# A change to a kernel

A Trainium2 kernel in raw Bass. Each change is traced through the code before it is run; then its result is given, and at the end why.

## The inputs

From the reference program:

~~~python
kernel_name = 'mk_perceiver_d1_seqx_r4_7c4dc3'
~~~

The reference program's inputs, by name, type and shape:

~~~text
x: float32 [1, 128, 256]
ctx_1024: float32 [1, 12544, 256]
L0_xattn_Wq: float32 [256, 256]
L0_xattn_bq: float32 [256]
L0_xattn_Wk: float32 [256, 256]
L0_xattn_bk: float32 [256]
L0_xattn_Wv: float32 [256, 256]
L0_xattn_bv: float32 [256]
L0_attn_w_ln1: float32 [256]
L0_attn_w_ln2: float32 [256]
L0_attn_W_qkvz: float32 [256, 3072]
L0_attn_W_ba: float32 [256, 16]
L0_attn_conv_w: float32 [2048, 4]
L0_attn_dt_bias: float32 [8]
L0_attn_A_log: float32 [8]
L0_attn_gate_norm_w: float32 [128]
L0_attn_W_out: float32 [1024, 256]
L0_attn_W_router: float32 [256, 8]
L0_attn_W_gate_e: float32 [8, 256, 128]
L0_attn_W_up_e: float32 [8, 256, 128]
L0_attn_W_down_e: float32 [8, 128, 256]
L0_ffn_rw1: float32 [256, 1024]
L0_ffn_rb1: float32 [1024]
L0_ffn_rw2: float32 [1024, 8]
L0_ffn_rb2: float32 [8]
L0_ffn_W1: float32 [8, 256, 1024]
L0_ffn_b1: float32 [8, 1024]
L0_ffn_W2: float32 [8, 1024, 256]
L0_ffn_b2: float32 [8, 256]
~~~

## The kernel

This version passes the check below. Parts that the changes do not touch are left out, as marked.

~~~python
from contextlib import ExitStack
import concourse.bass as bass
from concourse import mybir
P = 128
T = 128
D = 256
DC = D // P
S = 12544
GT = 7
NG = S // P // GT
RING = 4
GK = GT * P
HALF = GK // 2
SPLIT = HALF
POOL_SPLIT = 2 * P
HK, HV = 4, 8
KEY, VAL = HK * P, HV * P
CONV = 2 * KEY + VAL
NCH = CONV // P
E = 8
FF = 1024
FC = FF // P
SLOTS = 4
LEVELS = 7
CHANNELS = (1, 0, 2, 3)
Z_GAPS = {2: 2, 3: 3}
Q_LEVELS = (2, 3, 4, 5)
HIDDEN_BANKS = ((3, 4), (5, 6), (0, 7))
LN_EPS, RMS_EPS = 1e-5, 1e-6
NORM = 1.0 / 16.0
F32 = mybir.dt.float32
F32R = mybir.dt.float32r
U32 = mybir.dt.uint32
ALU = mybir.AluOpType
ACT = mybir.ActivationFunctionType
AX = mybir.AxisListType.X
def columns(sizes):
    at, out = 0, {}
    for name, n in sizes:
        out[name] = (at, at + n)
        at += n
    return out, at
EARLY, EARLY_N = columns([
# ... lines 44 to 48 left out
LEVELS_N = P // 2 + P * (LEVELS - 1)
EARLY_CUTS = (0, EARLY["wq"][0], EARLY["wv"][0], EARLY_N)
LATE, LATE_USED = columns([
    ("qkvz", DC * (CONV + VAL)), ("ba", DC * 2 * HV), ("out", HV * D), ("gate", DC * E * P),
    ("up", DC * E * P), ("down", E * D), ("router", DC * E), ("rw1", DC * FF), ("rw2", FC * E)])
EXPERT_N = DC * FF + FC * D
LATE_PARTS = 10
FIRST_PARTS = 5
W_SLOTS = 2
PART_N = -(-LATE_USED // LATE_PARTS)
LATE_N = PART_N * LATE_PARTS
# ... lines 60 to 62 left out
def perceiver(nc, early, levels, late, experts, ctx, ctx_T, bv, b2, out):
    with ExitStack() as stack:
        def sb(name, cols, dt=F32, rows=P):
            return stack.enter_context(nc.sbuf_tensor(name, [rows, cols], dt))
        def sem(name):
            return stack.enter_context(nc.semaphore(name))
        E_sb = sb("early_sb", EARLY_N)
        with ExitStack() as overlay:
            overlay.enter_context(nc.sbuf_tensor("first_parts", [P, FIRST_PARTS * PART_N], F32))
            T_parts = [overlay.enter_context(nc.sbuf_tensor(f"ctxT_{part}", [P, 2 * DC * SPLIT], F32R)) for part in ("hi", "lo")]
            G_parts = [overlay.enter_context(nc.sbuf_tensor(f"G_{part}", [P, D], F32R)) for part in ("hi", "lo")]
        W_sb = sb("late_sb", LATE_N + W_SLOTS * EXPERT_N)
        with ExitStack() as overlay:
            w2_hi, h_hi = [overlay.enter_context(nc.sbuf_tensor(name, [P, cols], F32R)) for name, cols in
                           (("w2_hi", 2 * FC * D), ("h_hi", 2 * FF))]
        R1 = sb("ring", RING * GT * D)
        def parts(overlay, name, cols):
            return [overlay.enter_context(nc.sbuf_tensor(f"{name}_{part}", [P, cols], F32R)) for part in ("hi", "lo")]
# ... lines 81 to 83 left out
        with ExitStack() as overlay:
            PT = parts(overlay, "probsT", GK)
        with ExitStack() as overlay:
            w2_lo, h_lo = [overlay.enter_context(nc.sbuf_tensor(name, [P, cols], F32R)) for name, cols in
# ... lines 88 to 93 left out
        psum = stack.enter_context(nc.psum_tensor("psum", [P, 8, 512], F32))
        bank = [psum[:, i, :] for i in range(8)]
        def early_at(name):
            a, b = EARLY[name]
            return E_sb[:, a:b]
        def late_at(name, **kw):
            a, b = LATE[name]
            return W_sb[:, a:b].rearrange("p (c n) -> p c n", **kw)
# ... lines 102 to 109 left out
        conv_w = early_at("conv_w").rearrange("p (c j) -> p c j", j=4)
# ... lines 111 to 113 left out
        w_qkvz = late_at("qkvz", c=DC)
# ... lines 115 to 126 left out
        G = R2[:, 4096:4096 + D]
# ... lines 128 to 131 left out
        AW = R1[:, 0:2048].rearrange("p (h a t) -> p h a t", h=HV, a=2)
        DT = R1[:, 2048:3072].rearrange("p (h t) -> p h t", h=HV)
# ... lines 134 to 136 left out
        XL = [R1[:, 4096:5120], R2[:, 6144:7168], R1[:, 4096:5120], R2[:, 6144:7168]]
        AL = [R1[:, 6144:7168], R2[:, 0:1024], R2[:, 2048:3072]]
        X = XL[3].rearrange("p (h t) -> p h t", h=HV)
        Bv = R1[:, 6144:7168].rearrange("p (h t) -> p h t", h=HV)
        qkvT = R2[:, 0:2048].rearrange("p (c t) -> p c t", c=NCH)
        squares = R2[:, 2048:3072].rearrange("p (c t) -> p c t", c=2 * HK)
        zs = R2[:, 3072:4096].rearrange("p (h t) -> p h t", h=HV)
        Z = R2[:, 6144:7168].rearrange("p (h t) -> p h t", h=HV)
        core = R2[:, 7168:8192].rearrange("p (h t) -> p h t", h=HV)
        rawv = core
        tap = gstrict
# ... lines 148 to 157 left out
        xT = sb("xT", D)
        QT = R2[:, 6784:7040]
        OT = R2[:, 7040:7296]
        scratch = R2[:, 7680:7936]
        hh = sb("hh", D)
        O = sb("O", D)
# ... lines 164 to 173 left out
        topi = sb("topi", 8, U32)
        def s_(name, a=0, b=None):
            lo, hi = smalls[name]
            return sm[:, lo + a:(hi if b is None else lo + b)]
# ... lines 178 to 194 left out
        w2_in = [sem(f"w2_in{r}") for r in range(SLOTS)]
        def half(t, c):
            return t[:, c * P:(c + 1) * P]
        def columns_at(t, b, shift, z):
            t = t[:, 512 * b:512 * b + 512]
            if shift == 0:
                return t.rearrange("p (f z i) -> p f z i", f=2, z=2)[:, :, z, :]
            return t.rearrange("p (z i f) -> p z f i", f=2, z=2)[:, z, :, :]
        def gram_at(k, other):
            o = bank[2][:, k * P:(k + 1) * P] if other else bank[1 if k < 2 else 7][:, k % 2 * P:(k % 2 + 1) * P]
            return o
        def state_columns(lv, b, z):
            return columns_at(XL[(lv - 1) // 2], b, (lv - 1) % 2, z)
        def pair_columns(lv, b):
            return columns_at(AL[(lv - 1) // 2], b, (lv - 1) % 2, 1)
        def next_columns(lv, b, z):
            return XL[lv // 2][:, 512 * b:512 * b + 512].rearrange("p (c f z i) -> p z f i c", c=2, f=2, z=2)[:, z, :, :, :]
        def low_order(t, b):
            return t[:, 512 * b:512 * b + 512].rearrange("p (l h m) -> p h m l", l=8, h=4)
        def middle_order(t, b):
            return t[:, 512 * b:512 * b + 512].rearrange("p (l h z) -> p h z l", l=32, h=4)
        def high_order(t, b):
            return t[:, 512 * b:512 * b + 512].rearrange("p (t h) -> p h t", h=4)
        def split(t):
            return t.rearrange("p f (i c) -> p f i c", c=2)
        def slot_full(e):
            return e // SLOTS * 16 + 16
        def slot_w1(e):
            return slots[e % SLOTS][:, 0:DC * FF].rearrange("p (c n) -> p c n", c=DC)
        def slot_w2(e):
            return slots[e % SLOTS][:, DC * FF:EXPERT_N].rearrange("p (c n) -> p c n", c=FC)
        def hidden_bank(e, b):
            return bank[HIDDEN_BANKS[e % 3][b]]
        block = stack.enter_context(nc.Block())
        @block.sync
        def _(sp):
            def early_part(i, done):
                at = slice(EARLY_CUTS[i], EARLY_CUTS[i + 1])
                sp.dma_start(E_sb[:, at], early[:, at]).then_inc(s[done], 16)
            early_part(0, "early_in")
            early_part(1, "wqk_in")
            sp.dma_start(bv_sb[:, :], bv).then_inc(s["rows_in"], 16)
            sp.dma_start(b2_sb[:, :], b2).then_inc(s["rows_in"], 16)
            ctx_g = ctx.rearrange("(p g t) d -> p g (t d)", p=P, g=NG)
            R1g = R1[:, :].rearrange("p (r n) -> p r n", r=RING)
            def group(g, r):
                sp.dma_start(R1g[:, r, :], ctx_g[:, g, :]).then_inc(ctx_in[r], 16)
            def part(i, done):
                sp.dma_start(W_sb[:, bass.ts(i, PART_N)], late[i, :, :]).then_inc(s[done], 16)
            def group_T(g, r):
                sp.dma_start(ringT[:, r].rearrange("p c k -> p (c k)"), ctx_T[g, :, :]).then_inc(ctxT_in[r], 16)
            def expert_w1(e):
                at = slice(0, DC * FF)
                sp.dma_start(slots[e % SLOTS][:, at], experts[e, :, at]).then_inc(w1_in[e % SLOTS], 16)
            def expert_w2(e):
                at = slice(DC * FF, EXPERT_N)
                sp.dma_start(slots[e % SLOTS][:, at], experts[e, :, at]).then_inc(w2_in[e % SLOTS], 16)
            def next_T(g, r):
                sp.wait_ge(s["scores_ready"], g + 1)
                group_T(g + RING, r)
            def next_N(g, r):
                sp.wait_ge(s["ctx_lo"], g + 1)
                group(g + RING, r)
            group_T(0, 0)
# ... lines 259 to 300 left out
            def ctx_lo_parts(g, r):
                pool.wait_ge(s["ctx_hi"], g + 1)
                nc.gpsimd.tensor_tensor(ctxNv[1][:, r % 2], ring[:, r], ctxNv[0][:, r % 2], ALU.subtract).then_inc(s["ctx_lo"], 1)
            def ctxT_lo_parts(g, r):
                pool.wait_ge(s["T_hi"], g - 2)
                nc.gpsimd.tensor_tensor(Tv[1][:, r % 2, :, 0:POOL_SPLIT], ringT[:, r, :, 0:POOL_SPLIT], Tv[0][:, r % 2, :, 0:POOL_SPLIT], ALU.subtract).then_inc(s["T_lo"], 1)
# ... lines 307 to 370 left out
        def _(pe):
            def keep_warm(n):
                for _ in range(n):
                    nc.tensor.matmul(bank[7][:, 0:P], warm[:, :], warm[:, :], start=True, stop=True)
            def transposes(pairs, done):
                for o, i in pairs:
                    last = nc.tensor.transpose(o, i, ident)
                last.then_inc(done, 1)
            def wide(o, lhs, rhs, n=DC):
                for c in range(n):
                    last = nc.tensor.matmul(o, lhs(c), rhs(c), start=(c == 0), stop=(c == n - 1))
                return last
            def tick(n):
                for _ in range(n):
                    nc.tensor.matmul(bank[7][0:64, 0:64], warm[:, 0:64], warm[:, 0:64], start=True, stop=True)
# ... lines 386 to 431 left out
            def probs_transposes(g, first=False):
                pe.wait_ge(s["exp_done"], g + 1)
                if not first:
                    pe.wait_ge(s["probsT_lo"], g * 2)
                for q, tiles in ((0, range(0, 4)), (1, range(4, 7))):
                    transposes([(bank[4 + q][:, (t % 4) * P:(t % 4 + 1) * P], probs[:, t * P:(t + 1) * P]) for t in tiles],
                               s["probs_transposed"])
# ... lines 439 to 453 left out
            def attend_last(g, r):
                pe.wait_ge(s["acc_done"], g + 1)
                pe.wait_ge(s["ctx_hi"], g + 1)
                for a, b in ((0, 0), (1, 0), (0, 1)):
                    for t in range(GT):
                        if t % 4 == 0:
                            if b == 1:
                                pe.wait_ge(s["ctx_lo"], g + t // 4 + 1)
                            else:
                                pe.wait_ge(s["probsT_lo"] if a == 1 else s["probsT_hi"], g * 2 + t // 4 + 1)
                            if (t, a, b) == (4, 0, 0):
                                pe.wait_ge(s["last_hi"], 1)
# ... lines 466 to 486 left out
            for c in range(DC):
                pe.wait_ge(s["acc_done"], NG + 2 + c)
                nc.tensor.transpose(half(bank[2 * c], 0), half(O, c), ident).then_inc(s["o_T"], 1)
            for c in range(DC):
                pe.wait_ge(s["o_copied"], c + 1)
# ... lines 492 to 494 left out
            pe.wait_ge(s["late_in"], 16 * FIRST_PARTS)
            pe.wait_ge(s["xz_done"], 1)
            transposes([(bank[5 + c][:, 0:P], half(xn, c)) for c in range(DC)], s["xz_T"])
            keep_warm(3)
            pe.wait_ge(s["xz_copied"], 2)
            wide(bank[7][:, 0:2 * HV], lambda c: half(xT, c), lambda c: w_ba[:, c, :]).then_inc(s["ba_done"], 1)
            def project(i):
                for k in range(4):
                    n = 4 * CHANNELS[i] + k
                    last = wide(bank[1 + i][:, k * P:(k + 1) * P], lambda c: w_qkvz[:, c, n * P:(n + 1) * P], lambda c: half(xT, c))
                last.then_inc(s["proj_bank"], 1)
            def project_z(h):
                last = wide(bank[5 if h < 4 else 2][:, h % 4 * P:(h % 4 + 1) * P], lambda c: half(xT, c),
                            lambda c: w_qkvz[:, c, CONV + P * h:CONV + P * (h + 1)])
                if h % 4 == 3:
                    last.then_inc(s["z_done"], 1)
            project(0)
            project(1)
            project(2)
            pe.wait_ge(s["x_ident"], 3)
            pe.wait_ge(s["ba_read"], 1)
            for b in range(2):
                for k in range(4):
                    last = nc.tensor.matmul(bank[0 if b == 0 else 7][:, k * P:(k + 1) * P], gstrict[:, 4 * b + k, :], tri, start=True, stop=True)
                last.then_inc(s["decay_done"], 1)
            project(3)
            def lengths(first, o):
                for c in range(first, first + HK):
                    last = nc.tensor.matmul(o[:, c:c + 1], squares[:, c, :], ones[:, 0:1], start=True, stop=True)
                last.then_inc(s["n2_done"], 1)
            def gram(k, other):
                return nc.tensor.matmul(gram_at(k, other), qkvT[:, HK + k, :], qkvT[:, HK + k if other == 0 else k, :], start=True, stop=True)
            pe.wait_ge(s["sq_done"], 1)
            lengths(HK, bank[6])
            pe.wait_ge(s["k_done"], 1)
            pe.wait_ge(s["exp_decay"], 2)
            for k in range(HK):
                last = gram(k, 0)
                if k % 2:
                    last.then_inc(s["gram_done"], 1)
            project_z(0)
            project_z(1)
            def first_transposes(b):
                pe.wait_ge(s["raw_v"], b + 1)
                pe.wait_ge(s["aw_done"], 4 * b + 4)
                transposes([(bank[3 + b][:, k * P:(k + 1) * P], AW[:, 4 * b + k, 0, :]) for k in range(4)], s["an_T"])
            first_transposes(0)
            pe.wait_ge(s["silu_done"], 1)
            for k in range(HK):
                last = gram(k, 1)
# ... lines 545 to 547 left out
            def value_transposes(b):
                pe.wait_ge(s["n2_read"], 1)
                if b == 1:
                    pe.wait_ge(s["aq_done"], 8)
                pe.wait_ge(s["silu_done"], 2 + b)
                transposes([(bank[1 + b][:, k * P:(k + 1) * P], qkvT[:, 2 * HK + 4 * b + k, :]) for k in range(4)], s["vT_done"])
            for lv in range(1, LEVELS):
# ... lines 555 to 589 left out
            for b in range(2):
                pe.wait_ge(s["za_done"] if b == 0 else s["zb_done"], 1)
                pe.wait_ge(s["bv_done"], b + 1)
                pe.wait_ge(s["zs_done"], 1)
# ... lines 594 to 599 left out
            def core_transposes(b):
                pe.wait_ge(s["core_dve"], b + 1)
                if b == 0:
                    pe.wait_ge(s["core_act"], 1)
                transposes([(bank[3 + b][:, k * P:(k + 1) * P], core[:, 4 * b + k, :]) for k in range(4)], s["core_T"])
            def project_out(heads):
                pe.wait_ge(s["coreT_done"], heads[0] // 4 + 1)
                for h in heads:
                    last = nc.tensor.matmul(bank[0][:, 0:D], coreT[:, h, :], w_out[:, h, :], start=(h == 0), stop=(h == HV - 1))
                return last
# ... lines 610 to 622 left out
            def gate_up(b, o, w):
                wide(bank[o + b][:, :], lambda c: half(xT, c), lambda c: w[:, c, 512 * b:512 * (b + 1)]).then_inc(s["gu_mm"], 1)
            def products(b):
                pe.wait_ge(s["prod_done"], 4 * b + 4)
                transposes([(bank[3 + b][:, k * P:(k + 1) * P], prod[:, 4 * b + k, :]) for k in range(4)], s["prod_T"])
            def downs(experts):
                pe.wait_ge(s["prodT_done"], experts[0] // 4 + 1)
                for e in experts:
                    last = nc.tensor.matmul(bank[0][:, 0:D], prodT[:, e, :], w_down[:, e, :], start=(e == 0), stop=(e == E - 1))
                return last
# ... lines 633 to 658 left out
            def hidden(e):
                w1 = slot_w1(e)
                pe.wait_ge(w1_in[e % SLOTS], slot_full(e))
                for b in range(2):
                    for k in range(4):
                        n = 4 * b + k
                        last = wide(hidden_bank(e, b)[:, k * P:(k + 1) * P], lambda c: w1[:, c, n * P:(n + 1) * P], lambda c: half(xT, c))
                    last.then_inc(s["h_mm"], 1)
            def output(e):
                pe.wait_ge(s["y_free"], e + 1)
                terms = [(n, a, b) for chunks in (range(4), range(4, FC)) for a, b in ((0, 0), (1, 0), (0, 1)) for n in chunks]
                for t, (n, a, b) in enumerate(terms):
                    if t % 12 == 0:
                        pe.wait_ge(s["w2_lo_done"], e * 2 + (t // 12 + 1))
                        pe.wait_ge(s["h_lo_done"], e * 2 + (t // 12 + 3))
                    last = nc.tensor.matmul(bank[1 + e % 2][:, 0:D], hT[a][:, e % 2, n, :], w2[b][:, e % 2, n, :],
                                            start=(t == 0), stop=(t == len(terms) - 1))
                last.then_inc(s["y_mm"], 1)
# ... lines 677 to 693 left out
        def _(act):
            chain = [0]
            def link(ins):
                chain[0] += 1
                ins.then_inc(s["act_chain"], 1)
                act.wait_ge(s["act_chain"], chain[0])
# ... lines 700 to 713 left out
            def exps(g, r, first=False):
                act.wait_ge(s["max_ready"], g + 1)
                if not first:
                    act.wait_ge(s["probs_transposed"], g * 2)
                act.wait_ge(s["acc_done"], g + 1)
                b = r % 2
                nc.scalar.activation(probs[:, :].rearrange("p (z k) -> p z k", z=2), psum[:, 2 * b:2 * b + 2, 0:HALF], ACT.Exp,
                                     bias=s_("nb", b, b + 1), accum_out=s_("rowsum", b, b + 1)).then_inc(s["exp_done"], 1)
                nc.scalar.activation(s_("al", b, b + 1), s_("M", (r + 1) % RING, (r + 1) % RING + 1), ACT.Exp, scale=-1.0,
                                     bias=s_("M", r, r + 1)).then_inc(s["alpha_done"], 1)
            def ctx_hi_parts(g, r, filled, first=False):
                act.wait_ge(ctx_in[r], filled)
                if not first:
                    act.wait_ge(s["pv_done"], g - 1)
                nc.scalar.activation(ctxNv[0][:, r % 2], ring[:, r], ACT.Copy).then_inc(s["ctx_hi"], 1)
            def probs_hi_parts(g, first=False):
                if not first:
                    act.wait_ge(s["pv_done"], g)
                for q, tiles in ((0, 4), (1, 3)):
                    act.wait_ge(s["probs_transposed"], g * 2 + (q + 1))
                    nc.scalar.activation(probsT[0][:, 4 * q:4 * q + tiles, :], bank[4 + q][:, 0:tiles * P].rearrange("p (t q) -> p t q", q=T),
                                         ACT.Copy).then_inc(s["probsT_hi"], 1)
            ctx_hi_parts(0, 0, 16, first=True)
            exps(0, 0, first=True)
            probs_hi_parts(0, first=True)
            ctx_hi_parts(1, 1, 16, first=True)
            def ctxT_hi_parts(g, r, filled):
                act.wait_ge(ctxT_in[r], filled)
                act.wait_ge(s["scores_ready"], g - 1)
                nc.scalar.activation(Tv[0][:, r % 2], ringT[:, r, :, 0:SPLIT], ACT.Copy).then_inc(s["T_hi"], 1)
            with act.Fori(0, 2) as i:
                for j in range(RING):
# ... lines 746 to 758 left out
            act.wait_ge(s["pv_done"], g - 1)
            nc.scalar.activation(ctxNv[0][:, g % 2, at], ring[:, g % RING, at], ACT.Copy).then_inc(s["ctx_hi"], 1)
            exps(NG - 1, (NG - 1) % RING)
            probs_hi_parts(NG - 1)
            for c in range(DC):
                act.wait_ge(s["o_T"], c + 1)
                nc.scalar.activation(half(OT, c), bank[2 * c][:, 0:P], ACT.Copy).then_inc(s["o_copied"], 1)
            act.wait_ge(s["var_done"], 2)
            nc.scalar.activation(s_("sd", 1, 2), s_("mv", 1, 2), ACT.Sqrt, bias=s_("eps", 1, 2), scale=1.0 + RMS_EPS).then_inc(s["sd1_done"], 1)
            nc.scalar.activation(s_("sd", 0, 1), s_("mv", 1, 2), ACT.Sqrt, bias=s_("eps", 0, 1)).then_inc(s["sd1_done"], 1)
            act.wait_ge(s["xz_T"], 1)
            nc.scalar.activation(half(xT, 1), bank[6][:, 0:P], ACT.Copy, scale=s_("w1p", 1, 2)).then_inc(s["xz_copied"], 1)
            link(nc.scalar.activation(s_("spare", 1, 2), s_("eps", 3, 4), ACT.Exp))
            act.wait_ge(s["tables_in"], 16)
            act.wait_ge(s["u_ready"], 1)
            link(nc.scalar.activation(s_("au"), s_("u"), ACT.Abs))
            nc.scalar.activation(s_("sp"), s_("au"), ACT.Exp, scale=-1.0).then_inc(s["ln1p_exp"], 1)
            act.wait_ge(s["ln1p_first"], 1)
            nc.scalar.activation(s_("f"), s_("ms"), ACT.Exp).then_inc(s["ln1p_exp"], 1)
            for i in range(2):
                act.wait_ge(s["proj_bank"], i + 1)
                for k in range(4):
                    n = 4 * CHANNELS[i] + k
                    last = nc.scalar.activation(qkvT[:, n, :], bank[1 + i][:, k * P:(k + 1) * P], ACT.Copy, scale=conv_w[:, n, 3:4])
                last.then_inc(s["tap0_done"], 1)
                if i == 0:
                    link(nc.scalar.activation(s_("beta"), s_("ba", 0, HV), ACT.Tanh, scale=0.5))
                    nc.scalar.activation(s_("beta"), s_("beta"), ACT.Identity, scale=-0.5, bias=s_("marks", 7, 8)).then_inc(s["tanh_kb"], 1)
            act.wait_ge(s["proj_bank"], 3)
            nc.scalar.activation(rawv[:, 0:4, :], bank[3][:, :].rearrange("p (h t) -> p h t", h=4), ACT.Copy).then_inc(s["raw_v"], 1)
            def decays(b):
                act.wait_ge(s["decay_done"], b + 1)
                nc.scalar.activation(DT[:, 4 * b:4 * b + 4, :], bank[0 if b == 0 else 7][:, :].rearrange("p (h t) -> p h t", h=4),
                                     ACT.Exp).then_inc(s["exp_decay"], 1)
            def square(i, done):
                at = slice(4 * CHANNELS[i], 4 * CHANNELS[i] + 4)
                nc.scalar.activation(squares[:, at, :], qkvT[:, at, :], ACT.Square).then_inc(s["sq_done"], 1)
            decays(0)
            act.wait_ge(s["conv_done"], 1)
            nc.scalar.activation(bank[5][:, :].rearrange("p (k t) -> p k t", k=HK), qkvT[:, HK:2 * HK, :], ACT.Tanh, scale=0.5).then_inc(s["tanh_kb"], 1)
            decays(1)
            act.wait_ge(s["k_done"], 1)
            square(0, 1)
            nc.scalar.activation(s_("spare", 1, 2), s_("eps", 3, 4), ACT.Silu).then_inc(s["act_chain"], 1)
            chain[0] += 1
            act.wait_ge(s["proj_bank"], 4)
            nc.scalar.activation(rawv[:, 4:8, :], bank[4][:, :].rearrange("p (h t) -> p h t", h=4), ACT.Copy).then_inc(s["raw_v"], 1)
            act.wait_ge(s["conv_done"], 2)
            nc.scalar.activation(qkvT[:, 0:HK, :], qkvT[:, 0:HK, :], ACT.Silu).then_inc(s["silu_done"], 1)
            act.wait_ge(s["silu_done"], 1)
            square(1, 2)
            def silu_v(b):
                act.wait_ge(s["conv_v"], b + 1)
                at = slice(2 * HK + 4 * b, 2 * HK + 4 * b + 4)
                nc.scalar.activation(qkvT[:, at, :], qkvT[:, at, :], ACT.Silu).then_inc(s["silu_done"], 1)
            def silu_z(b):
                act.wait_ge(s["z_done"], b + 1)
                nc.scalar.activation(zs[:, 4 * b:4 * b + 4, :], bank[5 if b == 0 else 2][:, :].rearrange("p (h t) -> p h t", h=4), ACT.Silu).then_inc(s["zs_done"], 1)
            def copy_xt(lv):
                for b in range(2):
                    act.wait_ge(s["xt_T"], 2 * (lv - 1) + b + 1)
                    nc.scalar.activation(XT2[:, 2 * b:2 * b + 2, :], bank[3 + b][:, 0:2 * P].rearrange("p (g t) -> p g t", t=P), ACT.Copy)\
                        .then_inc(s["xt_done"], 1)
            def keep_columns(lv):
                for b in range(2):
                    nc.scalar.activation(next_columns(lv, b, 1), split(state_columns(lv, b, 1)), ACT.Copy).then_inc(s["xc_done"], 1)
            for b in range(2):
                act.wait_ge(s["aw_done"], 4 * b + 4)
                nc.scalar.activation(low_order(AL[0], b), AW[:, 4 * b:4 * b + 4, 0, :].rearrange("p h (m l) -> p h m l", l=8), ACT.Copy)\
                    .then_inc(s["al_low"], 1)
            def keep_high(b):
                nc.scalar.activation(high_order(AL[2], b), AW[:, 4 * b:4 * b + 4, 0, :], ACT.Copy).then_inc(s["al_high"], 1)
            copy_xt(1)
            act.wait_ge(s["n2_done"], 2)
            keep_high(0)
            silu_v(0)
            copy_xt(2)
            keep_columns(2)
            copy_xt(3)
            keep_high(1)
            copy_xt(4)
            keep_columns(4)
            silu_z(0)
            copy_xt(5)
            silu_v(1)
            copy_xt(6)
            keep_columns(6)
            act.wait_ge(s["zt_mm"], 2)
            nc.scalar.activation(Z[:, 4:8, :], bank[4][:, :].rearrange("p (h t) -> p h t", h=4), ACT.Copy, scale=-1.0).then_inc(s["zb_done"], 1)
            act.wait_ge(s["o_mm"], 1)
            nc.scalar.activation(squares[:, 0:4, :], bank[5][:, :].rearrange("p (h t) -> p h t", h=4), ACT.Square).then_inc(s["osq_done"], 1)
            act.wait_ge(s["o_mm"], 2)
# ... lines 851 to 855 left out
            act.wait_ge(s["f_done"], 1)
            nc.scalar.activation(core[:, 3, :], core[:, 3, :], ACT.Copy, scale=s_("f", 3, 4)).then_inc(s["core_act"], 1)
            for b in range(2):
                act.wait_ge(s["core_T"], b + 1)
                nc.scalar.activation(coreT[:, 4 * b:4 * b + 4, :], bank[3 + b][:, :].rearrange("p (h t) -> p h t", h=4), ACT.Copy,
                                     scale=early_at("gate_norm")).then_inc(s["coreT_done"], 1)
            nc.scalar.activation(s_("spare", 0, 1), s_("eps", 3, 4), ACT.Sqrt).then_inc(s["act_chain"], 1)
            chain[0] += 1
            act.wait_ge(s["h_done"], 1)
            act.wait_ge(s["x2_T"], 1)
            nc.scalar.activation(half(xT, 1), bank[2][:, 0:P], ACT.Copy, scale=s_("w2p", 1, 2)).then_inc(s["x2_copied"], 1)
            link(nc.scalar.activation(scratch[:, :], hh[:, :], ACT.Square, accum_out=s_("sd", 0, 1)))
            nc.scalar.activation(s_("sd", 1, 2), s_("sd", 0, 1), ACT.Sqrt, scale=1.0 / D, bias=s_("eps", 2, 3)).then_inc(s["hsd_done"], 1)
            act.wait_ge(s["dm_in"], 1)
            nc.scalar.activation(s_("th"), s_("dm", 0, 1), ACT.Tanh, scale=0.5).then_inc(s["tanh_done"], 1)
            for b in range(2):
                act.wait_ge(s["x2_done"], 1)
                act.wait_ge(s["gu_mm"], 2 * b + 1)
                nc.scalar.activation(gact[:, 4 * b:4 * b + 4, :], bank[3 + b][:, :].rearrange("p (h t) -> p h t", h=4), ACT.Silu,
                                     scale=s_("rs", 0, 1)).then_inc(s["gact_done"], 1)
            for b in range(2):
                act.wait_ge(s["prod_T"], b + 1)
                nc.scalar.activation(prodT[:, 4 * b:4 * b + 4, :], bank[3 + b][:, :].rearrange("p (h t) -> p h t", h=4), ACT.Copy).then_inc(s["prodT_done"], 1)
            act.wait_ge(s["var_done"], 3)
            nc.scalar.activation(s_("sd", 0, 1), s_("mv", 1, 2), ACT.Sqrt, bias=s_("eps", 0, 1)).then_inc(s["ln_sd"], 1)
# ... lines 881 to 886 left out
            act.wait_ge(s["dm_in"], 2)
            nc.scalar.activation(s_("th"), s_("dm", 0, 1), ACT.Tanh, scale=0.5).then_inc(s["tanh_done"], 1)
            a = EARLY["b1"][0]
            act.wait_ge(s["moe_mm"], 1)
# ... lines 891 to 909 left out
        def _(dve):
            V = nc.vector
            chain = [0]
            def link(ins):
                chain[0] += 1
                ins.then_inc(s["dve_chain"], 1)
                dve.wait_ge(s["dve_chain"], chain[0])
            def moments(t):
                link(V.bn_stats(s_("stats"), t))
                return V.bn_aggr(s_("mv"), s_("stats"))
# ... lines 920 to 945 left out
            def maxima(g, r):
                b = r % 2
                dve.wait_ge(s["scores_ready"], g + 1)
                V.tensor_reduce(s_("mx"), psum[:, 2 * b:2 * b + 2, 0:HALF], mybir.AxisListType.XY, ALU.max).then_inc(s["mx_done"], 1)
                dve.wait_ge(s["mx_done"], g * 2 + 1)
                new = s_("M", (r + 1) % RING, (r + 1) % RING + 1)
                V.tensor_scalar(new, s_("mx"), s_("qb"), s_("M", r, r + 1), ALU.add, ALU.max).then_inc(s["mx_done"], 1)
                dve.wait_ge(s["mx_done"], g * 2 + 2)
                V.tensor_scalar(s_("nb", b, b + 1), new, -1.0, s_("qb"), ALU.mult, ALU.add).then_inc(s["max_ready"], 1)
            def accumulate(g, b):
                dve.wait_ge(s["pv_done"], g + 1)
                dve.wait_ge(s["acc_done"], g + 2)
                V.scalar_tensor_tensor(O[:, :], O[:, :], s_("al", b, b + 1), bank[6 + b][:, 0:D], ALU.mult, ALU.add).then_inc(s["acc_done"], 1)
            def sums(g, b, first=False):
                dve.wait_ge(s["exp_done"], g + 1)
                dve.wait_ge(s["alpha_done"], g + 1)
                if not first:
                    dve.wait_ge(s["l_done"], g)
                V.tensor_scalar(s_("l"), s_("l"), s_("al", b, b + 1), s_("rowsum", b, b + 1), ALU.mult, ALU.add).then_inc(s["l_done"], 1)
            def probs_lo_parts(g):
                for q, tiles in ((0, 4), (1, 3)):
                    dve.wait_ge(s["probsT_hi"], g * 2 + (q + 1))
                    V.tensor_tensor(probsT[1][:, 4 * q:4 * q + tiles, :], bank[4 + q][:, 0:tiles * P].rearrange("p (t q) -> p t q", q=T),
                                    probsT[0][:, 4 * q:4 * q + tiles, :], ALU.subtract).then_inc(s["probsT_lo"], 1)
            def ctxT_lo_rest(g, r):
                dve.wait_ge(s["T_hi"], g - 2)
                at = slice(POOL_SPLIT, SPLIT)
                V.tensor_tensor(Tv[1][:, r % 2, :, at], ringT[:, r, :, at], Tv[0][:, r % 2, :, at], ALU.subtract).then_inc(s["T_lo_rest"], 1)
            maxima(0, 0)
            maxima(1, 1)
# ... lines 976 to 991 left out
            dve.wait_ge(s["pv_done"], g + 1)
            V.tensor_copy(ctxNv[0][:, (NG - 1) % 2, at], ring[:, (NG - 1) % RING, at]).then_inc(s["last_hi"], 1)
            probs_lo_parts(g + 1)
            g = NG - 1
# ... lines 996 to 1010 left out
            link(V.reciprocal(s_("rs", 1, 2), s_("sd", 1, 2)))
            V.tensor_scalar(xn[:, :], x1[:, :], s_("mv", 0, 1), s_("rs", 1, 2), ALU.subtract, ALU.mult).then_inc(s["xz_done"], 1)
            dve.wait_ge(s["sd1_done"], 2)
            link(V.reciprocal(s_("rs", 0, 1), s_("sd", 0, 1)))
            V.tensor_scalar(h0[:, :], x1[:, :], s_("mv", 0, 1), s_("rs", 0, 1), ALU.subtract, ALU.mult).then_inc(s["h0_done"], 1)
            dve.wait_ge(s["xz_T"], 1)
            V.tensor_scalar(half(xT, 0), bank[5][:, 0:P], s_("w1p", 0, 1), None, ALU.mult).then_inc(s["xz_copied"], 1)
            dve.wait_ge(s["ba_done"], 1)
            V.tensor_copy(s_("ba"), bank[7][:, 0:2 * HV]).then_inc(s["ba_read"], 1)
            dve.wait_ge(s["ba_read"], 1)
            dve.wait_ge(s["tables_in"], 16)
            V.tensor_tensor(s_("u"), s_("ba", HV, 2 * HV), early_at("dt_bias"), ALU.add).then_inc(s["u_ready"], 1)
            dve.wait_ge(s["ln1p_exp"], 1)
            V.tensor_scalar(s_("n2"), s_("sp"), 4.0, 6.0, ALU.mult, ALU.add).then_inc(s["dve_chain"], 1)
            V.scalar_tensor_tensor(s_("kap"), s_("sp"), 6.0, s_("sp"), ALU.add, ALU.mult).then_inc(s["dve_chain"], 1)
            chain[0] += 2
            dve.wait_ge(s["dve_chain"], chain[0])
            link(V.reciprocal(s_("n2"), s_("n2")))
            V.tensor_tensor(s_("ms"), s_("kap"), s_("n2"), ALU.mult).then_inc(s["ln1p_first"], 1)
            dve.wait_ge(s["ln1p_first"], 1)
            link(V.scalar_tensor_tensor(s_("au"), s_("u"), 0.0, s_("ms"), ALU.max, ALU.add))
            dve.wait_ge(s["ln1p_exp"], 2)
            V.scalar_tensor_tensor(s_("n2"), s_("sp"), 1.0, s_("f"), ALU.add, ALU.add).then_inc(s["dve_chain"], 1)
            V.scalar_tensor_tensor(s_("kap"), s_("sp"), 1.0, s_("f"), ALU.add, ALU.subtract).then_inc(s["dve_chain"], 1)
            chain[0] += 2
            dve.wait_ge(s["dve_chain"], chain[0])
            link(V.reciprocal(s_("n2"), s_("n2")))
            link(V.scalar_tensor_tensor(s_("kap"), s_("kap"), 2.0, s_("n2"), ALU.mult, ALU.mult))
            link(V.tensor_tensor(s_("sp"), s_("kap"), s_("au"), ALU.add))
            V.scalar_tensor_tensor(s_("g"), s_("sp"), -1.0, s_("negA"), ALU.mult, ALU.mult).then_inc(s["rates_done"], 1)
            def taps(i, shifts):
                dve.wait_ge(s["tap0_done"], i + 1)
                for d in shifts:
                    for k in range(4):
                        n = 4 * CHANNELS[i] + k
                        last = V.scalar_tensor_tensor(qkvT[:, n, d:T], bank[1 + i][:, k * P:(k + 1) * P - d], conv_w[:, n, 3 - d:4 - d],
                                                      qkvT[:, n, d:T], ALU.mult, ALU.add)
                        last.then_inc(s["conv_done" if d == 3 and k == 3 else "dve_chain"], 1)
                    chain[0] += 4 if d < 3 else 3
                    dve.wait_ge(s["dve_chain"], chain[0])
            taps(0, (1, 2, 3))
            taps(1, (1,))
            dve.wait_ge(s["tanh_kb"], 2)
            dve.wait_ge(s["conv_done"], 1)
            k = qkvT[:, HK:2 * HK, :]
            V.scalar_tensor_tensor(k, bank[5][:, :].rearrange("p (k t) -> p k t", k=HK), 1.0, k, ALU.add, ALU.mult).then_inc(s["k_done"], 1)
            taps(1, (2, 3))
            dve.wait_ge(s["n2_done"], 1)
            V.tensor_scalar(s_("n2", HK, 2 * HK), bank[6][:, HK:2 * HK], 4 * RMS_EPS, None, ALU.add).then_inc(s["kn_in"], 1)
            dve.wait_ge(s["kn_in"], 1)
            link(V.reciprocal(bank[6][:, 0:HK], s_("n2", HK, 2 * HK)))
            link(V.tensor_tensor(s_("kap").rearrange("p (k r) -> p k r", r=2), s_("beta").rearrange("p (k r) -> p k r", r=2),
                                 bank[6][:, 0:HK].rearrange("p (k r) -> p k r", r=1).to_broadcast([P, HK, 2]), ALU.mult))
            def decay_gram(h, other):
                return V.scalar_tensor_tensor(AW[:, h, other, :], gram_at(h // 2, other), s_("kap", h, h + 1), DT[:, h, :], ALU.mult, ALU.mult)
# ... lines 1066 to 1079 left out
            def values(b):
                dve.wait_ge(s["vT_done"], b + 1)
                dve.wait_ge(s["kn_done"], 1)
                V.tensor_tensor(Bv[:, 4 * b:4 * b + 4, :].rearrange("p (k r) t -> p k (r t)", r=2),
                                bank[1 + b][:, :].rearrange("p (k r) -> p k r", k=2),
                                s_("kn", 2 * b, 2 * b + 2).rearrange("p (k r) -> p k r", r=1).to_broadcast([P, 2, 2 * P]), ALU.mult).then_inc(s["bv_done"], 1)
# ... lines 1086 to 1115 left out
            def mean_squares(b):
                dve.wait_ge(s["osq_done"], b + 1)
                if b == 0:
                    link(V.tensor_reduce(s_("ms", 0, 4), squares[:, 0:4, :], AX, ALU.add))
                ms = s_("ms", 4 * b, 4 * b + 4).rearrange("p (k r) -> p k r", r=2)
                V.scalar_tensor_tensor(ms, ms, 1.0 / P, s_("eq", 2 * b, 2 * b + 2).rearrange("p (k r) -> p k r", r=1).to_broadcast([P, 2, 2]),
                                       ALU.mult, ALU.add).then_inc(s["ms_done"], 1)
            def gate_output(b):
                dve.wait_ge(s["zs_done"], b + 1)
                V.tensor_tensor(core[:, 4 * b:4 * b + 4, :], bank[5 + b][:, :].rearrange("p (h t) -> p h t", h=4), zs[:, 4 * b:4 * b + 4, :],
                                ALU.mult).then_inc(s["zo_done"], 1)
            def normalize(b, heads):
                dve.wait_ge(s["zo_done"], b + 1)
                dve.wait_ge(s["f_done"], b + 1)
                for h in heads[:-1]:
                    V.tensor_scalar(core[:, h, :], core[:, h, :], s_("f", h, h + 1), None, ALU.mult).then_inc(s["dve_chain"], 1)
                    chain[0] += 1
                h = heads[-1]
                V.tensor_scalar(core[:, h, :], core[:, h, :], s_("f", h, h + 1), None, ALU.mult).then_inc(s["core_dve"], 1)
# ... lines 1135 to 1150 left out
            def gates(out, turn, scale):
                link(V.max(s_("top"), s_("lg")))
                link(V.max_index(topi[:, :], s_("top"), s_("lg")))
                V.tensor_scalar(s_("dm", 0, 1), s_("top", 0, 1), s_("top", 1, 2), scale, ALU.subtract, ALU.mult).then_inc(s["dm_in"], 1)
                link(V.tensor_copy(s_("idf"), topi[:, :]))
                link(V.tensor_scalar(s_("e1"), early_at("iota"), s_("idf", 0, 1), None, ALU.is_equal))
                link(V.tensor_scalar(s_("e2"), early_at("iota"), s_("idf", 1, 2), None, ALU.is_equal))
                dve.wait_ge(s["tanh_done"], turn)
                link(V.tensor_scalar(s_("w", 0, 1), s_("th"), 0.5, 0.5, ALU.mult, ALU.add))
                link(V.tensor_scalar(s_("w", 1, 2), s_("th"), -0.5, 0.5, ALU.mult, ALU.add))
                link(V.tensor_scalar(s_("e1"), s_("e1"), s_("w", 0, 1), None, ALU.mult))
                return V.scalar_tensor_tensor(out, s_("e2"), s_("w", 1, 2), s_("e1"), ALU.mult, ALU.add)
# ... lines 1163 to 1192 left out
            def add_output(e):
                dve.wait_ge(s["y_mm"], e + 3)
                dve.wait_ge(s["y_free"], e + 2)
                V.scalar_tensor_tensor(O[:, :], bank[1 + e % 2][:, 0:D], s_("gate", e, e + 1), O[:, :], ALU.mult, ALU.add)\
                    .then_inc(s["y_free" if e < E - 1 else "out_ready"], 1)
# ... lines 1198 to 1215 left out
def _chunks(w):
    k, n = w.shape
    return w.reshape(k // P, P, n).transpose(1, 0, 2).reshape(P, -1)
def _constants():
    import numpy as np
    s, t = np.arange(P)[:, None], np.arange(P)[None, :]
    out = {
        "ident": (s == t), "tri": (s <= t), "strict": (s > t),
        "iota": np.broadcast_to(np.arange(E), (P, E)), "ones": np.ones((P, 1)),
    }
    return {k: v.astype(np.float32) for k, v in out.items()}
def _level_masks():
    import numpy as np
    t, c = np.arange(P)[:, None], np.arange(P // 2)[None, :]
    masks = [t == 2 * c + 1]
    for lv in range(1, LEVELS):
        block = np.arange(P) % 2 ** (LEVELS - lv)
        masks.append(block[:, None] == block[None, :])
    return np.concatenate(masks, axis=1).astype(np.float32)
def kernel(**inputs):
# ... lines 1236 to 1240 left out
    def rows(v):
        return np.broadcast_to(v[None, :], (P, v.shape[0]))
    def cols(v):
        return v.reshape(-1, P).T
# ... lines 1245 to 1255 left out
    def by_input(w):
        return w.transpose(1, 0, 2).reshape(w.shape[1], -1)
# ... lines 1258 to 1274 left out
    args = [nc.dram_tensor(k, v.shape, mybir.dt.from_np(v.dtype), kind="ExternalInput").ap() for k, v in arrays.items()]
    args.append(nc.dram_tensor("out_0", (1, T, D), F32, kind="ExternalOutput").ap().rearrange("b t d -> (b t) d"))
# ... lines 1277 to 1280 left out
~~~

## The check

Each version is built for the chip and then run in the instruction-level simulator with its race detector on. The run must end, and the outputs must be finite and agree with the reference within bounds. A version can fail by a data race, a semaphore race, a deadlock, NaN or inf, wrong values, a read of memory that it has not written, or a refusal by the build. The simulator fills memory that was never written with NaN and refuses most reads of bytes that still belong to an earlier tile.

## Change 1, to the kernel above

~~~diff
--- before.py
+++ after.py
@@ -23,7 +23,7 @@
 SLOTS = 4
 LEVELS = 7
 CHANNELS = (1, 0, 2, 3)
-Z_GAPS = {2: 2, 3: 3}
+Z_GAPS = {2: 0, 3: 1, 4: 2, 5: 3}
 Q_LEVELS = (2, 3, 4, 5)
 HIDDEN_BANKS = ((3, 4), (5, 6), (0, 7))
 LN_EPS, RMS_EPS = 1e-5, 1e-6
@@ -203,6 +203,12 @@
         def gram_at(k, other):
             o = bank[2][:, k * P:(k + 1) * P] if other else bank[1 if k < 2 else 7][:, k % 2 * P:(k % 2 + 1) * P]
             return o
+        def raw_at(i, k):
+            o = bank[1 + i]
+            if i == 0 and k >= 2:
+                o = bank[6]
+            at = k % 2 if i == 0 else k
+            return o[:, at * P:(at + 1) * P]
         def state_columns(lv, b, z):
             return columns_at(XL[(lv - 1) // 2], b, (lv - 1) % 2, z)
         def pair_columns(lv, b):
@@ -498,11 +504,12 @@
             keep_warm(3)
             pe.wait_ge(s["xz_copied"], 2)
             wide(bank[7][:, 0:2 * HV], lambda c: half(xT, c), lambda c: w_ba[:, c, :]).then_inc(s["ba_done"], 1)
-            def project(i):
-                for k in range(4):
+            def project(i, heads=range(4)):
+                for k in heads:
                     n = 4 * CHANNELS[i] + k
-                    last = wide(bank[1 + i][:, k * P:(k + 1) * P], lambda c: w_qkvz[:, c, n * P:(n + 1) * P], lambda c: half(xT, c))
-                last.then_inc(s["proj_bank"], 1)
+                    last = wide(raw_at(i, k), lambda c: w_qkvz[:, c, n * P:(n + 1) * P], lambda c: half(xT, c))
+                    if k == 3 or (i, k) == (0, 1):
+                        last.then_inc(s["proj_bank"], 1)
             def project_z(h):
                 last = wide(bank[5 if h < 4 else 2][:, h % 4 * P:(h % 4 + 1) * P], lambda c: half(xT, c),
                             lambda c: w_qkvz[:, c, CONV + P * h:CONV + P * (h + 1)])
@@ -517,7 +524,7 @@
                 for k in range(4):
                     last = nc.tensor.matmul(bank[0 if b == 0 else 7][:, k * P:(k + 1) * P], gstrict[:, 4 * b + k, :], tri, start=True, stop=True)
                 last.then_inc(s["decay_done"], 1)
-            project(3)
+            project(3, range(0, 2))
             def lengths(first, o):
                 for c in range(first, first + HK):
                     last = nc.tensor.matmul(o[:, c:c + 1], squares[:, c, :], ones[:, 0:1], start=True, stop=True)
@@ -532,8 +539,7 @@
                 last = gram(k, 0)
                 if k % 2:
                     last.then_inc(s["gram_done"], 1)
-            project_z(0)
-            project_z(1)
+            project(3, range(2, 4))
             def first_transposes(b):
                 pe.wait_ge(s["raw_v"], b + 1)
                 pe.wait_ge(s["aw_done"], 4 * b + 4)
@@ -773,18 +779,20 @@
             act.wait_ge(s["u_ready"], 1)
             link(nc.scalar.activation(s_("au"), s_("u"), ACT.Abs))
             nc.scalar.activation(s_("sp"), s_("au"), ACT.Exp, scale=-1.0).then_inc(s["ln1p_exp"], 1)
-            act.wait_ge(s["ln1p_first"], 1)
-            nc.scalar.activation(s_("f"), s_("ms"), ACT.Exp).then_inc(s["ln1p_exp"], 1)
             for i in range(2):
-                act.wait_ge(s["proj_bank"], i + 1)
                 for k in range(4):
+                    act.wait_ge(s["proj_bank"], 1 + k // 2 if i == 0 else 3)
                     n = 4 * CHANNELS[i] + k
-                    last = nc.scalar.activation(qkvT[:, n, :], bank[1 + i][:, k * P:(k + 1) * P], ACT.Copy, scale=conv_w[:, n, 3:4])
+                    last = nc.scalar.activation(qkvT[:, n, :], raw_at(i, k), ACT.Copy, scale=conv_w[:, n, 3:4])
+                    if (i, k) == (0, 1):
+                        last.then_inc(s["tap0_done"], 1)
+                        act.wait_ge(s["ln1p_first"], 1)
+                        nc.scalar.activation(s_("f"), s_("ms"), ACT.Exp).then_inc(s["ln1p_exp"], 1)
                 last.then_inc(s["tap0_done"], 1)
                 if i == 0:
                     link(nc.scalar.activation(s_("beta"), s_("ba", 0, HV), ACT.Tanh, scale=0.5))
                     nc.scalar.activation(s_("beta"), s_("beta"), ACT.Identity, scale=-0.5, bias=s_("marks", 7, 8)).then_inc(s["tanh_kb"], 1)
-            act.wait_ge(s["proj_bank"], 3)
+            act.wait_ge(s["proj_bank"], 4)
             nc.scalar.activation(rawv[:, 0:4, :], bank[3][:, :].rearrange("p (h t) -> p h t", h=4), ACT.Copy).then_inc(s["raw_v"], 1)
             def decays(b):
                 act.wait_ge(s["decay_done"], b + 1)
@@ -793,20 +801,18 @@
             def square(i, done):
                 at = slice(4 * CHANNELS[i], 4 * CHANNELS[i] + 4)
                 nc.scalar.activation(squares[:, at, :], qkvT[:, at, :], ACT.Square).then_inc(s["sq_done"], 1)
-            decays(0)
             act.wait_ge(s["conv_done"], 1)
             nc.scalar.activation(bank[5][:, :].rearrange("p (k t) -> p k t", k=HK), qkvT[:, HK:2 * HK, :], ACT.Tanh, scale=0.5).then_inc(s["tanh_kb"], 1)
-            decays(1)
+            decays(0)
             act.wait_ge(s["k_done"], 1)
             square(0, 1)
+            decays(1)
             nc.scalar.activation(s_("spare", 1, 2), s_("eps", 3, 4), ACT.Silu).then_inc(s["act_chain"], 1)
             chain[0] += 1
-            act.wait_ge(s["proj_bank"], 4)
-            nc.scalar.activation(rawv[:, 4:8, :], bank[4][:, :].rearrange("p (h t) -> p h t", h=4), ACT.Copy).then_inc(s["raw_v"], 1)
             act.wait_ge(s["conv_done"], 2)
             nc.scalar.activation(qkvT[:, 0:HK, :], qkvT[:, 0:HK, :], ACT.Silu).then_inc(s["silu_done"], 1)
-            act.wait_ge(s["silu_done"], 1)
-            square(1, 2)
+            act.wait_ge(s["proj_bank"], 5)
+            nc.scalar.activation(rawv[:, 4:8, :], bank[4][:, :].rearrange("p (h t) -> p h t", h=4), ACT.Copy).then_inc(s["raw_v"], 1)
             def silu_v(b):
                 act.wait_ge(s["conv_v"], b + 1)
                 at = slice(2 * HK + 4 * b, 2 * HK + 4 * b + 4)
@@ -826,6 +832,8 @@
                 act.wait_ge(s["aw_done"], 4 * b + 4)
                 nc.scalar.activation(low_order(AL[0], b), AW[:, 4 * b:4 * b + 4, 0, :].rearrange("p h (m l) -> p h m l", l=8), ACT.Copy)\
                     .then_inc(s["al_low"], 1)
+            act.wait_ge(s["silu_done"], 1)
+            square(1, 2)
             def keep_high(b):
                 nc.scalar.activation(high_order(AL[2], b), AW[:, 4 * b:4 * b + 4, 0, :], ACT.Copy).then_inc(s["al_high"], 1)
             copy_xt(1)
@@ -838,9 +846,9 @@
             keep_high(1)
             copy_xt(4)
             keep_columns(4)
-            silu_z(0)
             copy_xt(5)
             silu_v(1)
+            silu_z(0)
             copy_xt(6)
             keep_columns(6)
             act.wait_ge(s["zt_mm"], 2)
@@ -1020,6 +1028,7 @@
             dve.wait_ge(s["ba_read"], 1)
             dve.wait_ge(s["tables_in"], 16)
             V.tensor_tensor(s_("u"), s_("ba", HV, 2 * HV), early_at("dt_bias"), ALU.add).then_inc(s["u_ready"], 1)
+            link(V.tensor_scalar(s_("negA"), s_("negA"), -2.0, None, ALU.mult))
             dve.wait_ge(s["ln1p_exp"], 1)
             V.tensor_scalar(s_("n2"), s_("sp"), 4.0, 6.0, ALU.mult, ALU.add).then_inc(s["dve_chain"], 1)
             V.scalar_tensor_tensor(s_("kap"), s_("sp"), 6.0, s_("sp"), ALU.add, ALU.mult).then_inc(s["dve_chain"], 1)
@@ -1027,28 +1036,47 @@
             dve.wait_ge(s["dve_chain"], chain[0])
             link(V.reciprocal(s_("n2"), s_("n2")))
             V.tensor_tensor(s_("ms"), s_("kap"), s_("n2"), ALU.mult).then_inc(s["ln1p_first"], 1)
+            V.tensor_scalar(s_("sp"), s_("sp"), 1.0, None, ALU.add).then_inc(s["dve_chain"], 1)
+            chain[0] += 1
             dve.wait_ge(s["ln1p_first"], 1)
             link(V.scalar_tensor_tensor(s_("au"), s_("u"), 0.0, s_("ms"), ALU.max, ALU.add))
+            V.scalar_tensor_tensor(s_("au"), s_("au"), 0.5, s_("negA"), ALU.mult, ALU.mult).then_inc(s["dve_chain"], 1)
+            chain[0] += 1
+            def tap(i, d, k):
+                n = 4 * CHANNELS[i] + k
+                return V.scalar_tensor_tensor(qkvT[:, n, d:T], raw_at(i, k)[:, 0:P - d], conv_w[:, n, 3 - d:4 - d],
+                                              qkvT[:, n, d:T], ALU.mult, ALU.add)
+            def taps(i, shifts):
+                dve.wait_ge(s["tap0_done"], i + 2)
+                for d in shifts:
+                    for k in range(4):
+                        tap(i, d, k).then_inc(s["conv_done" if d == 3 and k == 3 else "dve_chain"], 1)
+                    chain[0] += 4 if d < 3 else 3
+                    dve.wait_ge(s["dve_chain"], chain[0])
             dve.wait_ge(s["ln1p_exp"], 2)
-            V.scalar_tensor_tensor(s_("n2"), s_("sp"), 1.0, s_("f"), ALU.add, ALU.add).then_inc(s["dve_chain"], 1)
-            V.scalar_tensor_tensor(s_("kap"), s_("sp"), 1.0, s_("f"), ALU.add, ALU.subtract).then_inc(s["dve_chain"], 1)
+            V.tensor_tensor(s_("n2"), s_("sp"), s_("f"), ALU.add).then_inc(s["dve_chain"], 1)
+            V.tensor_tensor(s_("kap"), s_("sp"), s_("f"), ALU.subtract).then_inc(s["dve_chain"], 1)
+            chain[0] += 2
+            dve.wait_ge(s["tap0_done"], 1)
+            tap(0, 1, 0).then_inc(s["dve_chain"], 1)
+            dve.wait_ge(s["dve_chain"], chain[0])
+            V.reciprocal(s_("n2"), s_("n2")).then_inc(s["dve_chain"], 1)
+            V.tensor_tensor(s_("kap"), s_("kap"), s_("negA"), ALU.mult).then_inc(s["dve_chain"], 1)
+            chain[0] += 3
+            dve.wait_ge(s["tap0_done"], 1)
+            tap(0, 1, 1).then_inc(s["dve_chain"], 1)
+            dve.wait_ge(s["dve_chain"], chain[0])
+            V.tensor_tensor(s_("kap"), s_("kap"), s_("n2"), ALU.mult).then_inc(s["dve_chain"], 1)
+            chain[0] += 2
+            dve.wait_ge(s["tap0_done"], 2)
+            tap(0, 1, 2).then_inc(s["dve_chain"], 1)
+            dve.wait_ge(s["dve_chain"], chain[0])
+            V.tensor_tensor(s_("g"), s_("kap"), s_("au"), ALU.add).then_inc(s["rates_done"], 1)
+            dve.wait_ge(s["tap0_done"], 2)
+            tap(0, 1, 3).then_inc(s["dve_chain"], 1)
             chain[0] += 2
             dve.wait_ge(s["dve_chain"], chain[0])
-            link(V.reciprocal(s_("n2"), s_("n2")))
-            link(V.scalar_tensor_tensor(s_("kap"), s_("kap"), 2.0, s_("n2"), ALU.mult, ALU.mult))
-            link(V.tensor_tensor(s_("sp"), s_("kap"), s_("au"), ALU.add))
-            V.scalar_tensor_tensor(s_("g"), s_("sp"), -1.0, s_("negA"), ALU.mult, ALU.mult).then_inc(s["rates_done"], 1)
-            def taps(i, shifts):
-                dve.wait_ge(s["tap0_done"], i + 1)
-                for d in shifts:
-                    for k in range(4):
-                        n = 4 * CHANNELS[i] + k
-                        last = V.scalar_tensor_tensor(qkvT[:, n, d:T], bank[1 + i][:, k * P:(k + 1) * P - d], conv_w[:, n, 3 - d:4 - d],
-                                                      qkvT[:, n, d:T], ALU.mult, ALU.add)
-                        last.then_inc(s["conv_done" if d == 3 and k == 3 else "dve_chain"], 1)
-                    chain[0] += 4 if d < 3 else 3
-                    dve.wait_ge(s["dve_chain"], chain[0])
-            taps(0, (1, 2, 3))
+            taps(0, (2, 3))
             taps(1, (1,))
             dve.wait_ge(s["tanh_kb"], 2)
             dve.wait_ge(s["conv_done"], 1)
~~~

### Trace

1. The hunks in order.
- `Z_GAPS` goes from `{2: 2, 3: 3}` to `{2: 0, 3: 1, 4: 2, 5: 3}`; the values look like heads of `project_z`.
- `raw_at(i, k)` is new: channel group 0 heads 2 and 3 move from bank 1 columns 256:512 to bank 6 columns 0:256.
- `project` takes `heads` and increments `proj_bank` also after (0, 1).
- `project(3)` splits around the grams; `project_z(0)` and `project_z(1)` go.
- ACT: `proj_bank` waits renumbered, the `f` Exp moved into the copy loop, an extra `tap0_done`, `decays`, `rawv[4:8]`, `square(1)` and `silu_z(0)` reordered.
- DVE: `negA` scaled by -2, the ln1p algebra rewritten, the first taps of group 0 interleaved.

2. `proj_bank` counts. project(0) gives 1 after k=1 and 2 after k=3. project(1) gives 3, project(2) gives 4, and project(3) gives 5 at k=3; its heads 0 and 1 give none, since (3,1) is not (0,1). ACT waits `1 + k // 2` for i=0 (1, 1, 2, 2), 3 for i=1, 4 for `rawv[0:4]`, 5 for `rawv[4:8]`. All agree. `last` is bound whenever the increment is reached.

3. `tap0_done`: ACT increments at (0,1), after i=0 and after i=1, giving 1, 2, 3. DVE waits 1 for taps of heads 0 and 1, 2 for heads 2 and 3, `taps(0,(2,3))` waits 2, `taps(1,...)` waits 3. All agree. ScalarE completes in FIFO order per the skill, and the increment rides on the later copy.

4. Bank 6 as a raw bank: who else uses it then? `transposes([(bank[5 + c]...)], s["xz_T"])` writes bank 6 columns 0:128; ACT reads it into `half(xT, 1)` with `xz_copied`, and PE waits `xz_copied` 2 before `ba`, hence before project(0). Closed for the write. Later `lengths(HK, bank[6])` writes columns 4:8 with start=True after `sq_done` 1. `sq_done` 1 follows `k_done`, which follows `conv_done` 1. `conv_done` 1 is the last tap of group 0 (d=3, k=3), so all reads of bank 6 have ended in VectorE order. ACT's copies of bank 6 precede. DVE then writes `bank[6][:, 0:HK]` after `n2_done`. No overlap.

5. Bank collisions, PE against readers. project(0) heads 2 and 3 write bank 6 while ACT reads bank 1 for heads 0 and 1 after `proj_bank` 1. This is what the split serves: different banks. DVE `tap(0,1,0)` and `tap(0,1,1)` read bank 1 after `tap0_done` 1, by which time ACT has finished (0,0) and (0,1). ACT then reads bank 6 for heads 2 and 3, while DVE reads bank 1. DVE reads bank 6 for heads 2 and 3 only after `tap0_done` 2, when ACT has left it. project(1) writes bank 2, ACT copies it after 3, and DVE taps it after 3. Clean.

6. Bank 1 afterwards: `gram_at(k<2)` writes bank 1 columns 0:256 after `k_done`, with taps of group 0 over. Bank 2: `gram(k, 1)` follows `silu_done` 1, which follows `conv_done` 2. Bank 7: `gram(2..3, 0)` writes columns 0:256 after `exp_decay` 2, so after `decays(1)` has read it. Closed.

7. Deadlock through the reorder of `decays(1)`. PE needs `sq_done` 1, `k_done` 1, `exp_decay` 2 before the grams. ACT: waits `conv_done` 1, writes Tanh to bank 5, `decays(0)`, waits `k_done`, `square(0)`, `decays(1)`. `decay_done` 1 and 2 come from PE before project(3)'s first half and need `x_ident` 3 and `ba_read`. `k_done` needs `tanh_kb` 2 and `conv_done` 1, on DVE after `taps(1,(1,))`, which needs `tap0_done` 3, set by ACT earlier. No cycle.
ACT waits `proj_bank` 4 for `rawv[0:4]` before `conv_done`; PE project(2) precedes any PE wait on ACT there. ACT waits `conv_done` 2 before `proj_bank` 5; DVE `taps(1,(2,3))` follows `k_done`. PE reaches project(3, 2..3) after the grams. Fine. `first_transposes(0)` waits `raw_v` 1 and `aw_done` 4; the `aw_done` producer is partly in unseen lines, needing `gram_done`.

8. `f` Exp within the loop: ACT at (0,1) waits `ln1p_first` 1 before copies (0,2) and (0,3). DVE raises `ln1p_first` after `ln1p_exp` 1, which ACT raised before. DVE has no `tap0_done` wait before `ln1p_first`. No cycle. `tap0_done` 1 is raised before that wait.

9. DVE chain by numbers, with base c after `ln1p_first`. `sp += 1` gives chain c+1 without a wait; its predecessor readers of `sp` (`n2`, `kap`) were waited for. ACT's read of `sp`? The `f` Exp reads `ms`, so no. `link(au)` brings chain to c+2 and waits c+2, so `sp` and `au` are both complete. `au = au*0.5*negA` makes c+3, unwaited. `n2 = sp + f` and `kap = sp - f` give c+5; `chain[0] += 2` makes c+5. Then `tap(0,1,0)` increments to c+6, and the wait is for c+5, `chain[0]` before counting the tap.
Can increments meet this wait differently? All increments come from one engine, and VectorE is strict FIFO per the skill, so c+5 means the first five are complete. Next `reciprocal(n2)` (c+7) and `kap *= negA` (c+8); `chain += 3` gives c+8. `tap(0,1,1)` makes c+9, wait c+8: covers both. `kap *= n2` makes c+10, `chain += 2` gives c+10; `tap(0,1,2)` is c+11, wait c+10. `g = kap + au` goes to `rates_done`. `tap(0,1,3)` is c+12, `chain += 2` gives c+12, wait c+12. Counts agree, and `au` at c+3 is covered.

10. Does the first tap-wait close tap d=2 after d=1? `taps(0,(2,3))` follows the wait for c+12, which covers all four first taps. In it d=2 adds 4 and waits, d=3 adds 3. Correct.

11. Algebra. Before: g = -(2·(sp+1-f)/(sp+1+f) + max(u,0)+ms)·negA. After: negA' = -2·negA; kap·negA'/n2 = -2·negA·(sp+1-f)/n2, and au·0.5·negA' = -au·negA. The sum is equal. `kap·n2` uses the reciprocal. `negA` is scaled in place through `link`; who wrote it, and is it read later? Its writer is not printed, but the passing code read it at the `g` line only. Where is it first written? If ACT writes it (an Exp of A_log), the old read came after `ln1p_exp` 2, an ACT increment; the new access comes after `ba_read`, `tables_in` and `u_ready`.ACT's printed writes never name `negA`. One printed later order is `ba_done`, which follows `xz_copied` 2, so a setup write queued earlier on ACT or DVE is complete. The writer itself lies in left-out lines, as does any second reader.

12. `square(1, 2)` now follows both `aw_done` waits (4 and 8). Could `aw_done` 8 need `sq_done` 2? The `AW[:, h, 0, :]` products need `gram(k, 0)`, `DT` and `kap`, and `kap` needs `n2_done` 1, from `sq_done` 1. None names `sq_done` 2. PE's wait for `sq_done` 2 presumably sits in left-out lines after `gram(k, 1)`, later than the `gram(k, 0)` work. DVE lines 1066 to 1079 are left out, so its internal order is not shown. Memory: `squares` is R2 2048:3072, the same bytes as `AL[2]`; `keep_high(0)` still follows the wait for `n2_done` 2, so `lengths` has read the squares first. The `low_order` copies write `AL[0]`, R1 6144:7168, disjoint.

13. Z heads. Heads 0 to 3 write bank 5, now at gaps 2 to 5 if the left-out loop uses the dictionary as before. Bank 5's Tanh was read by `k_done`, which PE waited for long before. `z_done` 1 comes after head 3 in level 5. ACT's `silu_z(0)` now stands after `copy_xt(5)` and `silu_v(1)`, before `copy_xt(6)`. PE needs no `zs_done` before level 6; the printed wait `zs_done` 1 is after the loop, ahead of bank 5's output matmuls. PE in level 5 may wait `xt_done` of level 5, which ACT raises before `silu_z(0)`. With the old position, after `copy_xt(4)`, ACT would have waited for head 3 of level 5; the move matches the dictionary. `silu_v(1)`, which `value_transposes(1)` needs, precedes `silu_z(0)`. `zs` is R2 3072:4096, which no printed `XL` or `AL` entry covers; the later write stays outside level buffers.

14. `project(3)` split on bank 4: the second half comes after the grams, each head with its own start. The start flag clears bits over the bank, not data, per the Trainium skill's PSUM page, and heads 0 and 1 are already closed sums. ACT reads bank 4 only at `proj_bank` 5. `first_transposes(1)` writes bank 4 behind `raw_v` 2. Operands stay legal: VectorE takes one PSUM tensor input in each tap, and the 0.5 and -2.0 are immediates.

15. Weighing. Counts on `proj_bank`, `tap0_done` and `dve_chain` agree, the algebra is equal, and the reordered waits form no visible cycle. The riskiest new access is bank 6 for heads 2 and 3, closed in front by `pe.wait_ge(s["xz_copied"], 2)` and behind by `pe.wait_ge(s["sq_done"], 1)`. What remains open is the hidden use of `negA` and the left-out level loop. The forecast is a pass.

Verdict before the run: it passes the check (chance of passing: 79 in 100).

### Result

The version passed the check. It also gave the right result on a Trainium2 chip.

## Why change 1 passed

A near version failed with a data race:

~~~text
PsumBankConflict: PSUM bank conflict (core 0): DVE READ(psum) and the earlier Activation READ(psum) both use PSUM bank 1, partitions 0-31, and nothing orders them: the earlier instruction is Activation instruction #100 and engine DVE is only synchronized with Activation instructions through #97.
Prior Instruction I-2009 : ACT Activation out=[dt.float32@work_set+896:[[8192, 128], [1, 128]]] in=[dt.float32@psum_set+896:[[4096, 128], [1, 128]], 0, dt.float32@early_sb_set+2232:[[2354, 128], [1, 1]], 0] func=ActivationFunctionType.Copy  update:S[tap0_done]++1
[cut]
~~~

From that version to this one (the hunks that bear on the fault; 2 others are left out):

~~~diff
--- before.py
+++ after.py
@@ -204,4 +204,10 @@
             o = bank[2][:, k * P:(k + 1) * P] if other else bank[1 if k < 2 else 7][:, k % 2 * P:(k % 2 + 1) * P]
             return o
+        def raw_at(i, k):
+            o = bank[1 + i]
+            if i == 0 and k >= 2:
+                o = bank[6]
+            at = k % 2 if i == 0 else k
+            return o[:, at * P:(at + 1) * P]
         def state_columns(lv, b, z):
             return columns_at(XL[(lv - 1) // 2], b, (lv - 1) % 2, z)
@@ -502,7 +508,7 @@
                 for k in heads:
                     n = 4 * CHANNELS[i] + k
-                    last = wide(bank[1 + i][:, k * P:(k + 1) * P], lambda c: w_qkvz[:, c, n * P:(n + 1) * P], lambda c: half(xT, c))
-                if heads[-1] == 3:
-                    last.then_inc(s["proj_bank"], 1)
+                    last = wide(raw_at(i, k), lambda c: w_qkvz[:, c, n * P:(n + 1) * P], lambda c: half(xT, c))
+                    if k == 3 or (i, k) == (0, 1):
+                        last.then_inc(s["proj_bank"], 1)
             def project_z(h):
                 last = wide(bank[5 if h < 4 else 2][:, h % 4 * P:(h % 4 + 1) * P], lambda c: half(xT, c),
@@ -775,11 +781,10 @@
             nc.scalar.activation(s_("sp"), s_("au"), ACT.Exp, scale=-1.0).then_inc(s["ln1p_exp"], 1)
             for i in range(2):
-                act.wait_ge(s["proj_bank"], i + 1)
                 for k in range(4):
+                    act.wait_ge(s["proj_bank"], 1 + k // 2 if i == 0 else 3)
                     n = 4 * CHANNELS[i] + k
-                    last = nc.scalar.activation(qkvT[:, n, :], bank[1 + i][:, k * P:(k + 1) * P], ACT.Copy, scale=conv_w[:, n, 3:4])
-                    if i == 0 and k < 3:
+                    last = nc.scalar.activation(qkvT[:, n, :], raw_at(i, k), ACT.Copy, scale=conv_w[:, n, 3:4])
+                    if (i, k) == (0, 1):
                         last.then_inc(s["tap0_done"], 1)
-                    if (i, k) == (0, 0):
                         act.wait_ge(s["ln1p_first"], 1)
                         nc.scalar.activation(s_("f"), s_("ms"), ACT.Exp).then_inc(s["ln1p_exp"], 1)
@@ -1040,8 +1045,8 @@
             def tap(i, d, k):
                 n = 4 * CHANNELS[i] + k
-                return V.scalar_tensor_tensor(qkvT[:, n, d:T], bank[1 + i][:, k * P:(k + 1) * P - d], conv_w[:, n, 3 - d:4 - d],
+                return V.scalar_tensor_tensor(qkvT[:, n, d:T], raw_at(i, k)[:, 0:P - d], conv_w[:, n, 3 - d:4 - d],
                                               qkvT[:, n, d:T], ALU.mult, ALU.add)
             def taps(i, shifts):
-                dve.wait_ge(s["tap0_done"], i + 4)
+                dve.wait_ge(s["tap0_done"], i + 2)
                 for d in shifts:
                     for k in range(4):
@@ -1059,14 +1064,14 @@
             V.tensor_tensor(s_("kap"), s_("kap"), s_("negA"), ALU.mult).then_inc(s["dve_chain"], 1)
             chain[0] += 3
-            dve.wait_ge(s["tap0_done"], 2)
+            dve.wait_ge(s["tap0_done"], 1)
             tap(0, 1, 1).then_inc(s["dve_chain"], 1)
             dve.wait_ge(s["dve_chain"], chain[0])
             V.tensor_tensor(s_("kap"), s_("kap"), s_("n2"), ALU.mult).then_inc(s["dve_chain"], 1)
             chain[0] += 2
-            dve.wait_ge(s["tap0_done"], 3)
+            dve.wait_ge(s["tap0_done"], 2)
             tap(0, 1, 2).then_inc(s["dve_chain"], 1)
             dve.wait_ge(s["dve_chain"], chain[0])
             V.tensor_tensor(s_("g"), s_("kap"), s_("au"), ALU.add).then_inc(s["rates_done"], 1)
-            dve.wait_ge(s["tap0_done"], 4)
+            dve.wait_ge(s["tap0_done"], 2)
             tap(0, 1, 3).then_inc(s["dve_chain"], 1)
             chain[0] += 2
~~~

The easiest place to break is ACT and DVE reading one PSUM bank together. The PSUM skill page states the rule that decides the case: two engines on one bank and 32-partition quadrant collide, reads against reads included. The message enforces it in the checker.

In the near version all four heads lay in bank 1, and ACT raised `tap0_done` per head. `tap(0, 1, 0)` waited only for 1, so ACT could still be copying other heads from bank 1. The prior instruction #100 reads `psum_set+896`, which is 512 + 384, bank 1 head 3. Counting back, #97 is likely the `f` Exp, reached through `ln1p_exp` 2. The DVE read is then likely `tap(0, 1, 0)`; the printed part of the message does not name it.

Here `raw_at` puts heads 2 and 3 in bank 6 through `o = bank[6]`. `if (i, k) == (0, 1)` raises `tap0_done` only when ACT has left bank 1. DVE reads bank 6 after `dve.wait_ge(s["tap0_done"], 2)`, when ACT has left that too.

PE is held apart likewise: `proj_bank` rises after head 1, so ACT reads bank 1 while PE writes bank 6. Before the change, a single `tap0_done` after all four copies kept DVE off the bank that ACT was reading, and a single `proj_bank` after all four heads kept ACT off the bank that PE was writing.

The trace in hindsight. The forecast was right. Step 5 decided it: it set ACT on bank 6 against DVE on bank 1, the pair the near version got wrong. Steps 2, 3 and 9 recount correctly, with `proj_bank` 1 to 5, `tap0_done` 1 to 3 and chain c+1 to c+12. Step 15 ranked bank 6's earlier and later users as riskiest, though the near run points to the shared bank 1 reads that step 5 closed. Steps 11, 12 and 13 rested partly on left-out lines: the writer of `negA` and any further reader, the `sq_done` 2 wait, and the level loop that uses `Z_GAPS`. The pass settles those doubts for the simulator's run, and the reported chip result was right as well.

To carry over. When a change lets a second engine start on part of a PSUM bank while the first engine is still reading other columns of it, check by bank and quadrant, not by column, that the semaphore value waited for is raised only after the first engine's last access to that bank.
